# A change to a kernel

A Trainium2 kernel in raw Bass. Each change is traced through the code before it is run; then its result is given, and at the end why.

## The inputs

From the reference program:

~~~python
kernel_name = 'mk_xattn_seq_d4_seqx_r8_76f3bd'
~~~

The reference program's inputs, by name, type and shape:

~~~text
x: float32 [64, 64, 256]
ctx_2048: float32 [64, 64, 256]
mask_BxS2_ik0: int32 [64, 64]
mask_Bx1xSxS2_ff0: float32 [64, 1, 64, 64]
L0_xattn_q_w: float32 [256, 256]
L0_xattn_q_b: float32 [256]
L0_xattn_kv_w: float32 [256, 512]
L0_xattn_kv_b: float32 [512]
L0_xattn_out_w: float32 [256, 256]
L0_xattn_out_b: float32 [256]
L0_xattn_postnorm_w: float32 [256]
L0_xattn_mlp_w1: float32 [256, 1024]
L0_xattn_mlp_b1: float32 [1024]
L0_xattn_mlp_w2: float32 [1024, 256]
L0_xattn_mlp_b2: float32 [256]
L1_xattn_ln1_w: float32 [256]
L1_xattn_ln1_b: float32 [256]
L1_xattn_ln2_w: float32 [256]
L1_xattn_ln2_b: float32 [256]
L1_xattn_maa_x: float32 [256]
L1_xattn_maa_w1: float32 [256, 160]
L1_xattn_maa_w2: float32 [5, 32, 256]
L1_xattn_maa_stack: float32 [1, 5, 256]
L1_xattn_time_decay: float32 [256]
L1_xattn_td_w1: float32 [256, 64]
L1_xattn_td_w2: float32 [64, 256]
L1_xattn_u: float32 [32, 8, 1]
L1_xattn_Wr: float32 [256, 256]
L1_xattn_Wk: float32 [256, 256]
L1_xattn_Wv: float32 [256, 256]
L1_xattn_Wg: float32 [256, 256]
L1_xattn_Wo: float32 [256, 256]
L1_xattn_gn_w: float32 [256]
L1_xattn_gn_b: float32 [256]
L1_xattn_ffn_maa_k: float32 [256]
L1_xattn_ffn_maa_r: float32 [256]
L1_xattn_Wfk: float32 [256, 256]
L1_xattn_Wfr: float32 [256, 256]
L1_xattn_Wfv: float32 [256, 256]
L2_xattn_w_q: float32 [256, 256]
L2_xattn_w_k: float32 [256, 256]
L2_xattn_w_v: float32 [256, 256]
L2_xattn_w_o: float32 [256, 256]
L2_xattn_alpha: float32 []
L3_xattn_Wq: float32 [256, 256]
L3_xattn_bq: float32 [256]
L3_xattn_Wk: float32 [256, 64]
L3_xattn_bk: float32 [64]
L3_xattn_Wv: float32 [256, 64]
L3_xattn_bv: float32 [64]
L3_xattn_Wo: float32 [256, 256]
L3_xattn_bo: float32 [256]
L3_xattn_gamma: float32 [256]
L3_xattn_beta: float32 [256]
~~~

## The kernel

This version passes the check below. Parts that the changes do not touch are left out, as marked.

~~~python
import numpy as np
import concourse.bass as bass
from concourse import mybir
from concourse.alu_op_type import AluOpType as ALU
from contextlib import ExitStack
F32 = mybir.dt.float32
I32 = mybir.dt.int32
ACT = mybir.ActivationFunctionType
AXX = mybir.AxisListType.X
B, S, C = 64, 64, 256
P = 128
KT = C // P
NB = 4
NT = NB * S
TT = NT // P
STEPS = B // (2 * NB)
NCH = 8
J = 8
HT = P // J
HID = 4 * C
W0 = 16
W3 = 8
MASKED = -1.0e30
NEWTON = 4
GN = 3 + 2 + 2 + 3 * NEWTON
WEIGHTS_A = [("ident", P), ("q0", 2 * C), ("k0", 2 * C), ("v0", 2 * C), ("o0", 2 * C), ("vec", 64), ("fv", 2 * C), ("ones0", 48), ("ones3", 64), ("bv3", 64)]
WEIGHTS_B = [("w1", 2 * HID), ("w2", 8 * C),
# ... lines 28 to 32 left out
NAT = [("l2q", 2 * C), ("l2k", 2 * C), ("l2v", 2 * C), ("l2o", 2 * C)]
VEC = {}
# ... lines 35 to 39 left out
ROWS = ["kv_b", "out_b", "mlp_b2", "bo", "gamma", "beta"]
def chunks(layer):
    out = []
    for c in range(NCH + 2):
        out += [(f"score{layer}", c, 1.2)] if c < NCH else []
        out += [(f"turn{layer}", c - 1, 0.8)] if 1 <= c <= NCH else []
        out += [(f"value{layer}", c - 2, 1.2)] if c >= 2 else []
    return out
def scans():
    out = []
    for q in range(9):
        out += [("scan", q, 2)] if q < 8 else []
        out += [("sum", q - 1, 1)] if q >= 1 else []
    return out
FIRST = [("q0", 0, 2), ("k0", 0, 3.5), ("v0", 0, 3.5)] + chunks(0) + [("out0", 0, 1), ("norm0", 0, 3), ("zturn", 0, 3)] \
# ... lines 55 to 57 left out
SECOND = [("ruk", 0, 1)] + scans() \
# ... lines 59 to 61 left out
def weave(a, b):
    rows = []
    for half, ahead, stages in (a, b):
        whole, at = sum(s[2] for s in stages), 0.0
        for name, i, length in stages:
            rows.append((at / whole, half, ahead, name, i))
            at += length
    return [r[1:] for r in sorted(rows, key=lambda r: r[0])]
HEAD = [(0, 0, name, i) for name, i, _ in FIRST]
BODY = weave((0, 0, SECOND), (1, 0, FIRST)) + weave((0, 1, FIRST), (1, 0, SECOND))
TAIL = weave((0, 0, SECOND), (1, 0, FIRST)) + [(1, 0, name, i) for name, i, _ in SECOND]
class Step:
    def __init__(self, count, ahead):
        self.count, self.ahead = count, ahead
    def __mul__(self, k):
        return Step(self.count * k, self.ahead * k)
    def __add__(self, c):
        return self.count + (self.ahead + c) if self.ahead + c else self.count
def run(engine, stage):
    for half, ahead, name, i in HEAD:
        stage(name, i, half, ahead)
    with engine.Fori(0, STEPS - 1) as it:
        for half, ahead, name, i in BODY:
            stage(name, i, half, Step(it + half, ahead - half))
    for half, ahead, name, i in TAIL:
        stage(name, i, half, STEPS - 1)
def columns(table):
    at, out = 0, {}
    for name, width in table:
        out[name] = (at, width)
        at += width
    return out, at
def build(nc, h_d, x_d, mask_d, amask_d, s0_d, wa_d, wb_d, nat_d, rows_d, out_d):
# ... lines 95 to 97 left out
    with ExitStack() as ctx:
        def sb(name, shape, dt=F32):
            return ctx.enter_context(nc.sbuf_tensor(name, shape, dt))
        def sem(name):
            return ctx.enter_context(nc.semaphore(name))
        def sems(name):
            return [sem(f"{name}_{h}") for h in range(2)]
        def sbs(name, shape, dt=F32):
            return [sb(f"{name}_{h}", shape, dt) for h in range(2)]
        wa = sb("wa", [P, na])
        wb = sb("wb", [P, nb])
        def w(name, k=None):
            t, (at, n) = (wa, ca[name]) if name in ca else (wb, cb[name])
            v = t[:, at:at + n]
            return v if k is None else v.rearrange("p (k n) -> p k n", k=2)[:, k, :]
        ident = w("ident")
        vec0 = ca["vec"][0]
        def vec(name, k=0):
            c = vec0 + VEC[name][0] + k
            return wa[:, c:c + 1]
        w2 = w("w2").rearrange("p (m n) -> p m n", m=8)
        rows = sb("rows", [P, len(ROWS), C])
        def row(name, n):
            return rows[:, ROWS.index(name), :].unsqueeze(1).broadcast_to([P, n, C])
        m_qk = sb("m_qk", [P, 2, C])
        m_vo = sb("m_vo", [P, 2, C])
# ... lines 124 to 128 left out
        hT = sbs("hT", [P, KT, NB, 2 * S])
        xN = sbs("xN", [P, TT, C])
        mint = sbs("mint", [P, NB, S], I32)
        m0 = sbs("m0", [P, NB, 2 * S])
        m3 = sbs("m3", [P, NB, S])
        s0 = sbs("s0", [P, KT, NB, J])
        big = sbs("big", [P, 2560])
        att = sbs("att", [P, 3104])
        v0 = sbs("v0s", [P, NB, 8, 48])
        v3 = sbs("v3s", [P, NB, 2, 2, 32])
        xaT = sbs("xaT", [P, KT, NB, S + 1])
        sx = sbs("sx", [P, KT, NB, S])
        tA = sbs("tA", [P, KT, NT])
        th = sbs("th", [P, 2, NT])
        kS = sbs("kS", [P, KT, NT])
        vS = sbs("vS", [P, KT, NT])
# ... lines 145 to 158 left out
        rc = sbs("rc", [P, 2 * P])
# ... lines 160 to 162 left out
        ps = [[ctx.enter_context(nc.psum_tensor(f"ps{h}{k}", [P, 512], F32)) for k in range(4)] for h in range(2)]
        sc = [[a[:, 512 * i:512 * (i + 1)] for i in range(2)] for a in att]
        pt = [a[:, 1024:1536] for a in att]
        kT = [a[:, 1536:2560].rearrange("p (k b s) -> p k b s", k=2, b=NB) for a in att]
        kz3 = [a[:, 1536:2560].rearrange("p (b v s) -> p b v s", b=NB, v=4) for a in att]
        aB = [[a[:, 520 * i:520 * (i + 1)].rearrange("p (j b s) -> p j b s", j=2, b=NB) for i in range(2)] for a in att]
        st = [[a[:, 1040 + 520 * i:1560 + 520 * i].rearrange("p (j b s) -> p j b s", j=2, b=NB) for i in range(2)] for a in att]
        pd = [[a[:, 2080 + 512 * i:2592 + 512 * i].rearrange("p (j n) -> p j n", j=2) for i in range(2)] for a in att]
        qz = [a[:, 0:1024].rearrange("p (k b v s) -> p k b v s", k=2, v=2, b=NB) for a in big]
        q3T = [a[:, 0:512].rearrange("p (k n) -> p k n", k=2) for a in big]
# ... lines 173 to 178 left out
        tS = [x[0] for x in xm]
# ... lines 180 to 182 left out
        def flat(t):
            return t.rearrange("p k n -> p (k n)")
        def kn(bank):
            return bank[:, :].rearrange("p (k n) -> p k n", k=2)
# ... lines 187 to 193 left out
        s_ps, s_sb, s_mx, s_sub, s_exp = sems("s_ps"), sems("s_sb"), sems("s_mx"), sems("s_sub"), sems("s_exp")
        t_ps, t_sb, o_ps, o_rc, o_sb = sems("t_ps"), sems("t_sb"), sems("o_ps"), sems("o_rc"), sems("o_sb")
# ... lines 196 to 204 left out
        m1_ps, m1_sb, m2_ps, m2_mx, xm_ok = sems("m1_ps"), sems("m1_sb"), sems("m2_ps"), sems("m2_mx"), sems("xm_ok")
# ... lines 206 to 208 left out
        a0_ok, a_ok, sc_ok, pd_ok, rd_ps = sems("a0_ok"), sems("a_ok"), sems("sc_ok"), sems("pd_ok"), sems("rd_ps")
# ... lines 210 to 221 left out
        def _(sp):
            def load(n, h):
                b0 = n * (2 * NB) + h * NB
                sp.dma_start(hT[h][:, :, :, :], h_d[:, :, bass.ds(b0, NB), :]).then_inc(ld_h[h], 16)
                sp.dma_start(xN[h][:, :, :], x_d[:, bass.ds(n * (2 * TT) + h * TT, TT), :]).then_inc(ld_x[h], 16)
                sp.dma_start(mint[h][:, :, :], mask_d[bass.ds(b0, NB), :].unsqueeze(0).broadcast_to([P, NB, S])).then_inc(ld_m[h], 16)
                sp.dma_start(s0[h][:, :, :, :], s0_d[:, :, bass.ds(b0, NB), :]).then_inc(ld_s[h], 16)
            def load_mask(n, h):
                b0 = n * (2 * NB) + h * NB
                for d in range(2):
                    sp.dma_start(m3[h][64 * d:64 * d + 64, :, :],
                                 amask_d[bass.ds(b0, NB), :, :].rearrange("b q k -> q b k")).then_inc(ld_3[h], 16)
            def copy_v(h, q):
                m, jp = q // 4, q % 4
                for i in range(2):
                    src = vS[h][2 * jp + i::J, m, :].unsqueeze(1).broadcast_to([HT, J, NT])
                    sp.dma_start(vx[h][q % 3][:, i, :], src).then_inc(vx_ok[h][q % 3], 16)
            def stage(name, i, h, n):
                if name == "ruk":
                    sp.wait_ge(pk_sb[h], n * 6 + 3)
                    copy_v(h, 0)
                    sp.wait_ge(pk_ps[h], n * 6 + 5)
                    copy_v(h, 1)
                    sp.wait_ge(pk_ps[h], n * 6 + 6)
                    copy_v(h, 2)
                if name == "scan" and i + 3 < 8:
                    sp.wait_ge(a_ok[h], n * 8 + i + 1)
                    copy_v(h, i + 3)
                last = isinstance(n, int) and n == STEPS - 1
                if name == "q3" and not last:
                    sp.wait_ge(kv3_ps[h], n * 2 + 2)
                    load(n + 1, h)
                if name == "norm3":
                    if not last:
                        sp.wait_ge(s_sb[h], n * 16 + 16)
                        load_mask(n + 1, h)
                    sp.wait_ge(fin_ok[h], n * 4 + 4)
                    sp.dma_start(out_d[:, bass.ds(n * (2 * TT) + h * TT, TT), :], n5[h][:, :, :]).then_inc(st_out[h], 16)
            sp.dma_start(wa[:, :], wa_d).then_inc(ld_w, 16)
            load(0, 0)
            sp.dma_start(att[1][:, 0:nn], nat_d).then_inc(ld_nat, 16)
            sp.dma_start(rows[:, :, :], rows_d.unsqueeze(0).broadcast_to([P, len(ROWS), C])).then_inc(ld_rows, 16)
            sp.dma_start(wb[:, :], wb_d).then_inc(ld_wb, 16)
            load(0, 1)
# ... lines 266 to 271 left out
        def _(pe):
            mm = nc.tensor.matmul
            def dense_T(out, weight, rhs):
                for m in range(2):
                    for k in range(2):
                        last = mm(out[:, m, :], weight(k)[:, m * P:(m + 1) * P], rhs(k), start=(k == 0), stop=(k == 1))
                return last
            def dense_N(out, lhs, weight, ks=2, tiles=range(TT)):
                for t in tiles:
                    for k in range(ks):
                        last = mm(out[:, t, :], lhs(k, t), weight(k), start=(k == 0), stop=(k == ks - 1))
                return last
            def turn_rows(h, bank, src):
                for t in range(TT):
                    for k in range(KT):
                        last = nc.tensor.transpose(kn(ps[h][bank])[:, k, t * P:(t + 1) * P], src[:, t, k * P:(k + 1) * P], ident)
                last.then_inc(xt_ps[h], 1)
            def tok(t):
                return slice(t * P, (t + 1) * P)
            def chunk_scores(n, h, layer, c):
                at, pair, r = layer * NCH + c, c // 4, c % 4
                g = slice(32 * r, 32 * r + 32)
                out = ps[h][c % 2]
                if c >= 2:
                    pe.wait_ge(s_sb[h], n * 16 + at - 1)
                for i in range(2):
                    b = 2 * pair + i
                    for k in range(2):
                        if layer == 0:
                            last = mm(out[:, (2 * i + k) * P:(2 * i + k + 1) * P], qz[h][g, k, b, :, :].rearrange("p v s -> p (v s)"),
                                      kT[h][g, k, b, :], start=True, stop=True)
                        else:
                            last = mm(out[k * S:(k + 1) * S, i * 4 * S:(i + 1) * 4 * S], q3T[h][g, k, b * S:(b + 1) * S],
                                      kz3[h][g, b, :, :].rearrange("p v s -> p (v s)"), start=True, stop=True)
                last.then_inc(s_ps[h], 1)
            def chunk_turn(n, h, layer, c):
                at = layer * NCH + c
                pe.wait_ge(s_exp[h], n * 16 + at + 1)
                if c >= 1:
                    pe.wait_ge(t_sb[h], n * 16 + at)
                for i in range(4):
                    last = nc.tensor.transpose(ps[h][2][:, i * P:(i + 1) * P], sc[h][c % 2][:, i * P:(i + 1) * P], ident)
                last.then_inc(t_ps[h], 1)
            def chunk_values(n, h, layer, c):
                at, pair, r = layer * NCH + c, c // 4, c % 4
                pe.wait_ge(t_sb[h], n * 16 + at + 1)
                if c == 4:
                    pe.wait_ge(o_sb[h], n * 16 + at)
                g = slice(32 * r, 32 * r + 32)
                for i in range(2):
                    b = 2 * pair + i
                    if layer == 0:
                        for k in range(2):
                            for v in range(2):
                                j = 2 * i + k
                                mm(ps[h][3][g, j * S:(j + 1) * S], v0[h][:, b, 4 * k + r, 16 * v:16 * v + 32],
                                   pt[h][:, (2 * j + v) * S:(2 * j + v + 1) * S], start=(v == 0), stop=(v == 1))
                    else:
                        for v in range(2):
                            mm(ps[h][3][g, i * P:(i + 1) * P], v3[h][:, b, r % 2, v, :],
                               pt[h][:, (2 * i + v) * P:(2 * i + v + 1) * P], start=(v == 0), stop=(v == 1))
                for v in range(2):
                    if layer == 0:
                        ones, p_v = w("ones0")[:, 16 * v:16 * v + 32], pt[h].rearrange("p (j v s) -> p v j s", j=4, v=2)[:, v, :, :]
                    else:
                        ones, p_v = w("ones3")[:, 32 * v:32 * v + 32], pt[h].rearrange("p (i v n) -> p v i n", i=2, v=2)[:, v, :, :]
                    last = mm(ps[h][3][g, 2 * P:4 * P], ones, p_v, start=(v == 0), stop=(v == 1))
                last.then_inc(o_ps[h], 1)
            def gather(n, h, q):
                m, jp = q // 4, q % 4
                out = kn(ps[h][3])
                if q == 0:
                    pe.wait_ge(cv_ok[h], n + 1)
                    pe.wait_ge(pk_sb[h], n * 6 + 4)
                    for k in range(KT):
                        mm(out[:, k, :], w("perm"), cv[h][:, k, :], start=(k == 0), stop=False, skip_group_check=True)
                pe.wait_ge(pd_ok[h], n * 8 + q + 1)
                for i in range(2):
                    last = mm(out[32 * jp:32 * jp + 32, m, :], w("sumh")[:, 32 * i:32 * i + 32], pd[h][q % 2][:, i, :], start=False,
                              stop=(q == 7 and i == 1), skip_group_check=True)
                last.then_inc(rd_ps[h], 1)
            MIX_BANK = (0, 1, 3, 2, 0)
            UP_BANK = (0, 1, 3, 2)
            def stage(name, i, h, n):
                if name == "q0":
                    pe.wait_ge(ld_h[h], n * 16 + 16)
                    pe.wait_ge(free_ps[h], n + 1)
                    dense_T(kn(ps[h][0]), lambda k: w("q0", k), lambda k: hT[h][:, k, :, S:2 * S]).then_inc(qkv_ps[h], 1)
                elif name == "k0":
                    for m in range(2):
# ... lines 362 to 386 left out
                elif name == "out0":
                    pe.wait_ge(o_sb[h], n * 16 + NCH)
                    dense_N(kn(ps[h][1]), lambda k, t: tA[h][:, k, tok(t)], lambda k: w("o0", k)).then_inc(pr_ps[h], 1)
                elif name == "zturn":
                    pe.wait_ge(xh_ok[h], n * 4 + 1)
# ... lines 392 to 413 left out
                        for k in range(2):
                            last = mm(kn(ps[h][2])[0:wide, m, :], w("m1", k)[:, m * P:m * P + wide], tA[h][:, k, :], start=(k == 0), stop=(k == 1))
                    last.then_inc(m1_ps[h], 1)
                elif name == "mix2":
                    if i == 0:
                        pe.wait_ge(m1_sb[h], n + 1)
                    if i == 4:
                        pe.wait_ge(m2_mx[h], n * 5 + 1)
                    g = slice(32 * (i % 4), 32 * (i % 4) + 32)
                    for m in range(2):
                        last = mm(kn(ps[h][MIX_BANK[i]])[:, m, :], w("m2", i // 4)[g, m * P:(m + 1) * P], th[h][g, i // 4, :], start=True, stop=True)
                    last.then_inc(m2_ps[h], 1)
                elif name == "pk":
                    pe.wait_ge(xm_ok[h], n * 5 + 1)
                    pe.wait_ge(m2_mx[h], n * 5 + 2)
# ... lines 429 to 468 left out
                elif name == "outg":
                    pe.wait_ge(og_ok[h], n + 1)
                    dense_N(kn(ps[h][1]), lambda k, t: tA[h][:, k, tok(t)], lambda k: w("wo", k)).then_inc(pr_ps[h], 1)
                elif name == "cturn":
                    pe.wait_ge(xh_ok[h], n * 4 + 4)
                    turn_rows(h, 2, n3[h])
                elif name == "fk":
                    pe.wait_ge(ff_d[h], n * 2 + 1)
                    dense_T(kn(ps[h][0]), lambda k: w("fk", k), lambda k: tA[h][:, k, :]).then_inc(ff_ps[h], 1)
                elif name == "l2k":
                    dense_T(kn(ps[h][2]), lambda k: m_qk[:, k, :], lambda k: hT[h][:, k, :, 0:S]).then_inc(l2_ps[h], 1)
                elif name == "fr":
                    pe.wait_ge(ff_d[h], n * 2 + 2)
                    dense_N(kn(ps[h][3]), lambda k, t: th[h][:, k, tok(t)], lambda k: w("fr", k)).then_inc(ff_ps[h], 1)
                elif name == "l2v":
                    pe.wait_ge(ff_a[h], n * 2 + 1)
                    for b in range(NB):
                        g = slice(64 * (b % 2), 64 * (b % 2) + 64)
                        for k in range(2):
                            last = mm(kn(ps[h][0])[g, b // 2, :], hT[h][:, k, b, 0:S], m_vo[:, k, :], start=(k == 0), stop=(k == 1))
                    last.then_inc(l2_ps[h], 1)
                elif name == "fv":
                    pe.wait_ge(kk_ok[h], n + 1)
# ... lines 492 to 496 left out
                elif name == "l2s":
                    pe.wait_ge(xt_sb[h], n * 6 + 5)
                    pe.wait_ge(l2_sb[h], n * 3 + 1)
                    for b in range(NB):
                        g = slice(64 * (b % 2), 64 * (b % 2) + 64)
                        for k in range(2):
                            last = mm(ps[h][1][g, (b // 2) * S:(b // 2) * S + S], tA[h][:, k, b * S:(b + 1) * S], tS[h][:, k, b * S:(b + 1) * S],
                                      start=(k == 0), stop=(k == 1))
                    last.then_inc(l2_ps[h], 1)
                elif name == "l2p":
# ... lines 507 to 519 left out
                    last.then_inc(kv3_ps[h], 1)
                elif name == "v3":
                    for b in range(NB):
                        for e in range(2):
                            for k in range(2):
                                last = mm(ps[h][0][64 * e:64 * e + 64, b * 64:(b + 1) * 64], hT[h][:, k, b, 0:S], w("v3", k),
                                          start=(k == 0), stop=(k == 1))
                    last.then_inc(kv3_ps[h], 1)
                elif name == "x3turn":
                    pe.wait_ge(pr_sb[h], n * 6 + 5)
                    turn_rows(h, 3, n1[h])
                elif name == "q3":
                    pe.wait_ge(xt_sb[h], n * 6 + 6)
                    dense_T(kn(ps[h][2]), lambda k: w("q3", k), lambda k: tA[h][:, k, :]).then_inc(l2_ps[h], 1)
                elif name == "out3":
                    pe.wait_ge(o_sb[h], n * 16 + 2 * NCH)
                    dense_N(kn(ps[h][1]), lambda k, t: tA[h][:, k, tok(t)], lambda k: w("o3", k)).then_inc(pr_ps[h], 1)
            nat = att[1][:, 0:nn].rearrange("p (m k n) -> p m k n", m=4, k=2)
            pe.wait_ge(ld_nat, 16)
# ... lines 539 to 550 left out
        def _(act):
            A = nc.scalar.activation
            def seqs(v):
                return v.rearrange("p (b s) -> p b s", b=NB)
            def affine(h, bank, name_w, name_b, dst):
                for k in range(2):
                    last = A(dst(k), seqs(kn(ps[h][bank])[:, k, :]), ACT.Identity, bias=vec(name_b, k), scale=vec(name_w, k))
                last.then_inc(xt_sb[h], 1)
            def stage(name, i, h, n):
# ... lines 560 to 570 left out
                elif name in ("score0", "score1"):
                    at = n * 16 + int(name[-1]) * NCH
                    act.wait_ge(s_sub[h], at + i + 1)
                    A(sc[h][i % 2], sc[h][i % 2], ACT.Exp).then_inc(s_exp[h], 1)
                elif name in ("turn0", "turn1"):
                    at = n * 16 + int(name[-1]) * NCH
                    act.wait_ge(t_ps[h], at + i + 1)
                    if i >= 1:
                        act.wait_ge(o_ps[h], at + i)
                    A(pt[h], ps[h][2][:, :], ACT.Copy).then_inc(t_sb[h], 1)
                elif name == "norm0":
                    act.wait_ge(pr_sb[h], n * 6 + 1)
# ... lines 583 to 599 left out
                elif name == "mix1":
                    act.wait_ge(m1_ps[h], n + 1)
                    A(th[h][:, 0, :], kn(ps[h][2])[:, 0, :], ACT.Tanh)
                    A(th[h][0:32, 1, :], kn(ps[h][2])[0:32, 1, :], ACT.Tanh).then_inc(m1_sb[h], 1)
                elif name == "pk":
                    act.wait_ge(pk_ps[h], n * 6 + 1)
                    A(flat(kS[h]), ps[h][1][:, :], ACT.Copy).then_inc(pk_sb[h], 1)
                elif name == "pw1":
                    act.wait_ge(pk_ps[h], n * 6 + 2)
                    A(th[h][0:64, 0, :], kn(ps[h][3])[0:64, 0, :], ACT.Tanh).then_inc(pk_sb[h], 1)
                elif name == "pv":
                    act.wait_ge(pk_ps[h], n * 6 + 3)
                    A(flat(vS[h]), ps[h][2][:, :], ACT.Copy).then_inc(pk_sb[h], 1)
                elif name == "pw2":
                    act.wait_ge(pk_ps[h], n * 6 + 4)
# ... lines 615 to 622 left out
                elif name == "pr":
                    act.wait_ge(pk_ps[h], n * 6 + 5)
                    A(flat(rS[h]), ps[h][0][:, :], ACT.Copy).then_inc(pk_sb[h], 1)
                elif name == "pg":
                    act.wait_ge(pk_ps[h], n * 6 + 6)
                    A(flat(gs[h]), ps[h][1][:, :], ACT.Tanh, scale=0.5).then_inc(tg_ok[h], 1)
                elif name == "scan":
                    m, jp = i // 4, i % 4
                    if i == 0:
                        act.wait_ge(ld_s[h], n * 16 + 16)
                    if i >= 2:
                        act.wait_ge(sc_ok[h], n * 8 + i - 1)
                    A(aB[h][i % 2][:, :, :, 0], s0[h][:, m, :, 2 * jp:2 * jp + 2].rearrange("p b j -> p j b"), ACT.Copy).then_inc(a0_ok[h], 1)
                elif name == "oturn":
                    act.wait_ge(rd_ps[h], n * 8 + 8)
                    A(flat(oT[h]), ps[h][3][:, :], ACT.Copy).then_inc(ot_sb[h], 1)
                elif name == "gturn":
                    act.wait_ge(xt_ps[h], n * 6 + 3)
# ... lines 641 to 651 left out
                elif name == "l2k":
                    act.wait_ge(l2_ps[h], n * 5 + 1)
                    A(flat(tS[h]), ps[h][2][:, :], ACT.Copy).then_inc(l2_sb[h], 1)
                elif name == "l2v":
                    act.wait_ge(l2_ps[h], n * 5 + 2)
                    A(flat(uS[h]), ps[h][0][:, :], ACT.Copy).then_inc(l2_sb[h], 1)
                elif name == "x2turn":
                    act.wait_ge(xt_ps[h], n * 6 + 5)
                    A(flat(tA[h]), ps[h][3][:, :], ACT.Copy).then_inc(xt_sb[h], 1)
                elif name == "l2s":
                    act.wait_ge(l2_mx[h], n * 3 + 2)
# ... lines 663 to 668 left out
                elif name == "l2p":
                    act.wait_ge(l2_ps[h], n * 5 + 4)
                    A(ptb[h].rearrange("p t n -> p (t n)"), ps[h][0][:, 0:2 * P], ACT.Copy).then_inc(l2_sb[h], 1)
                elif name == "k3":
                    act.wait_ge(kv3_ps[h], n * 2 + 1)
# ... lines 674 to 676 left out
                elif name == "x3turn":
                    act.wait_ge(xt_ps[h], n * 6 + 6)
                    A(flat(tA[h]), ps[h][3][:, :], ACT.Copy).then_inc(xt_sb[h], 1)
                elif name == "q3":
                    act.wait_ge(l2_ps[h], n * 5 + 5)
# ... lines 682 to 689 left out
        def _(pool):
            G = nc.gpsimd
            def inverse_root(n, h, m, src, at):
                G.tensor_tensor(vtmp[h][:, :], src, eps[:, at:at + TT], ALU.add).then_inc(rs_a[h], 1)
                pool.wait_ge(rs_a[h], n * 4 + m + 1)
                G.tensor_tensor(rstd[h][:, :], vtmp[h][:, :], power[:, 0:TT], ALU.pow).then_inc(rs_b[h], 1)
            def shift(n, h, m):
                pool.wait_ge(xt_sb[h], n * 6 + 2 * (m + 1))
                G.tensor_tensor(sx[h][:, :, :, :].rearrange("p k b s -> p (k b) s"),
                                xaT[h][:, :, :, 0:S].rearrange("p k b s -> p (k b) s"),
                                xaT[h][:, :, :, 1:S + 1].rearrange("p k b s -> p (k b) s"), ALU.subtract).then_inc(sx_ok[h], 1)
            def stage(name, i, h, n):
                if name == "v0":
                    pool.wait_ge(ld_rows, 16)
                    pool.wait_ge(ld_x[h], n * 16 + 16)
                    G.tensor_tensor(n1[h][:, :, :], xN[h][:, :, :], row("out_b", TT), ALU.add).then_inc(res[h], 1)
                elif name == "norm0":
                    pool.wait_ge(sq_ok[h], n + 1)
                    inverse_root(n, h, 0, ssq[h][:, :], 0)
                elif name == "zturn":
                    G.tensor_tensor(n4[h][:, :, :], xN[h][:, :, :], row("mlp_b2", TT), ALU.add).then_inc(res[h], 1)
                elif name == "norm1":
                    pool.wait_ge(bn_b[h], n * 3 + 1)
                    inverse_root(n, h, 1, mv[h][:, :, 1], 2)
                elif name == "xturn":
                    shift(n, h, 0)
                elif name == "mix2":
                    pool.wait_ge(m2_mx[h], n * 5 + i + 1)
                    v = flat(xm[h][i]).rearrange("p (k s) -> p k s", s=S)
                    G.tensor_tensor(v, v, xaT[h][:, :, :, 1:S + 1].rearrange("p k b s -> p (k b) s"), ALU.add).then_inc(xm_ok[h], 1)
                elif name == "scan":
                    m = i // 4
                    pool.wait_ge(sc_ok[h], n * 8 + i + 1)
                    if i == 0:
                        pool.wait_ge(pk_sb[h], n * 6 + 5)
                    if i >= 2:
                        pool.wait_ge(rd_ps[h], n * 8 + i - 1)
                    r = rS[h][:, m, :].rearrange("p (b s) -> p b s", b=NB).unsqueeze(1).broadcast_to([P, 2, NB, S])
                    G.tensor_tensor(pd[h][i % 2].rearrange("p j (b s) -> p j b s", b=NB), st[h][i % 2][:, :, :, 0:S], r, ALU.mult).then_inc(pd_ok[h], 1)
                elif name == "gnorm":
                    pool.wait_ge(gn_d[h], n * GN + 3)
                    G.tensor_tensor(n3[h][:, :, :], n2[h][:, :, :], n2[h][:, :, :], ALU.mult).then_inc(gn_p[h], 1)
                elif name == "gturn":
                    pool.wait_ge(xt_sb[h], n * 6 + 3)
                    pool.wait_ge(pk_sb[h], n * 6 + 6)
                    G.tensor_tensor(tA[h][:, :, :], tA[h][:, :, :], gs[h][:, :, :], ALU.mult).then_inc(og_ok[h], 1)
                elif name == "norm2":
                    pool.wait_ge(bn_b[h], n * 3 + 2)
                    inverse_root(n, h, 2, mv[h][:, :, 1], 2)
                elif name == "cturn":
                    shift(n, h, 1)
                elif name == "fk":
                    pool.wait_ge(ff_a[h], n * 2 + 1)
                    G.tensor_tensor(kS[h][:, :, :], rS[h][:, :, :], rS[h][:, :, :], ALU.mult).then_inc(kk_ok[h], 1)
                elif name == "fv":
                    pool.wait_ge(pr_sb[h], n * 6 + 4)
                    G.tensor_tensor(n2[h][:, :, :], n3[h][:, :, :], n4[h][:, :, :], ALU.add).then_inc(x2_ok[h], 1)
                elif name == "l2o":
                    pool.wait_ge(pr_sb[h], n * 6 + 5)
                    G.tensor_tensor(n2[h][:, :, :], n1[h][:, :, :], row("bo", TT), ALU.add).then_inc(res[h], 1)
                elif name == "norm3":
                    pool.wait_ge(bn_b[h], n * 3 + 3)
                    inverse_root(n, h, 3, mv[h][:, :, 1], 0)
                    pool.wait_ge(fin_ok[h], n * 4 + 1)
                    pool.wait_ge(st_out[h], n * 16 + 16)
                    G.tensor_tensor(n4[h][:, :, :], n3[h][:, :, :], row("gamma", TT), ALU.mult).then_inc(fin_ok[h], 1)
                    pool.wait_ge(fin_ok[h], n * 4 + 2)
                    G.tensor_tensor(n5[h][:, :, :], n4[h][:, :, :], row("beta", TT), ALU.add).then_inc(fin_ok[h], 2)
            for h in halves:
                G.memset(wS[h][:, :, :, :], 0.0)
# ... lines 760 to 769 left out
        def _(dve):
            V = nc.vector
            def softmax_scores(n, h, layer, c):
                groups = 4 if layer == 0 else 8
                at = n * 16 + layer * NCH
                pair = c // 4
                dve.wait_ge(s_ps[h], at + c + 1)
                if c >= 2:
                    dve.wait_ge(t_ps[h], at + c - 1)
                if layer == 0:
                    m = m0[h][:, 2 * pair:2 * pair + 2, :].unsqueeze(2).broadcast_to([P, 2, 2, 2 * S])
                else:
                    m = m3[h][:, 2 * pair:2 * pair + 2, :].unsqueeze(2).broadcast_to([P, 2, 4, S])
                k = groups // 2
                V.tensor_tensor(sc[h][c % 2].rearrange("p (b k s) -> p b k s", b=2, k=k),
                                ps[h][c % 2][:, :].rearrange("p (b k s) -> p b k s", b=2, k=k), m, ALU.add).then_inc(s_sb[h], 1)
                dve.wait_ge(s_sb[h], at + c + 1)
                V.tensor_reduce(mx[h][:, c % 2, 0:groups], sc[h][c % 2].rearrange("p (g k) -> p g k", g=groups), AXX, ALU.max).then_inc(s_mx[h], 1)
                dve.wait_ge(s_mx[h], at + c + 1)
                v = sc[h][c % 2].rearrange("p (g k) -> p g k", g=groups)
                V.tensor_tensor(v, v, mx[h][:, c % 2, 0:groups].unsqueeze(2).broadcast_to([P, groups, 512 // groups]), ALU.subtract).then_inc(s_sub[h], 1)
            def divide(n, h, layer, pair):
                at = n * 16 + layer * NCH + 4 * pair + 4
                dve.wait_ge(o_ps[h], at)
                V.reciprocal(rc[h][:, :], ps[h][3][:, 2 * P:4 * P]).then_inc(o_rc[h], 4)
                dve.wait_ge(o_rc[h], at)
                V.tensor_tensor(tA[h][:, :, pair * P:(pair + 1) * P].rearrange("p k (b s) -> p b k s", b=2),
                                ps[h][3][:, 0:2 * P].rearrange("p (b k s) -> p b k s", b=2, k=2),
                                rc[h][:, :].rearrange("p (b k s) -> p b k s", b=2, k=2), ALU.mult).then_inc(o_sb[h], 4)
            def layer_stats(n, h, m, src):
                for t in range(TT):
                    last = V.bn_stats(bns[h][:, t, :], src[:, t, :])
                last.then_inc(bn_a[h], 1)
                stats = n * 3 + m + 1
                dve.wait_ge(set_pool, 2)
                dve.wait_ge(bn_a[h], stats)
                for t in range(TT):
                    last = V.bn_aggr(mv[h][:, t, :], bns[h][:, t, :])
                last.then_inc(bn_b[h], 1)
            def layer_norm(n, h, m, dst, src):
                dve.wait_ge(rs_b[h], n * 4 + m + 1)
                for t in range(TT):
                    last = V.tensor_scalar(dst[:, t, :], src[:, t, :], mv[h][:, t, 0:1], rstd[h][:, t:t + 1], ALU.subtract, ALU.mult)
                return last
            def chain(n, h, k, ins):
                ins.then_inc(gn_d[h], 1)
                dve.wait_ge(gn_d[h], n * GN + k)
            def inverse_root(n, h, k, y, v, t):
                chain(n, h, k, V.tensor_scalar(t.bitcast(I32), v.bitcast(I32), 1, None, ALU.logical_shift_right))
                chain(n, h, k + 1, V.tensor_scalar(y.bitcast(I32), t.bitcast(I32), -1.0, float(0x5F3759DF), ALU.mult, ALU.add))
                for s in range(NEWTON):
                    chain(n, h, k + 2 + 3 * s, V.tensor_tensor(t, y, y, ALU.mult))
                    chain(n, h, k + 3 + 3 * s, V.scalar_tensor_tensor(t, t, -0.5, v, ALU.mult, ALU.mult))
                    chain(n, h, k + 4 + 3 * s, V.scalar_tensor_tensor(y, t, 1.5, y, ALU.add, ALU.mult))
            def stage(name, i, h, n):
                if name == "k0":
                    dve.wait_ge(ld_m[h], n * 16 + 16)
                    V.tensor_scalar(m0[h][:, :, 0:S], mint[h][:, :, :], 0.0, MASKED, ALU.is_equal, ALU.mult).then_inc(m0_ok[h], 1)
                elif name == "v0":
                    for j in range(2):
# ... lines 830 to 842 left out
                elif name == "norm0":
                    dve.wait_ge(pr_ps[h], n * 6 + 1)
                    dve.wait_ge(res[h], n * 3 + 1)
                    V.tensor_tensor(n1[h][:, :, :], kn(ps[h][1]), n1[h][:, :, :], ALU.add).then_inc(pr_sb[h], 1)
                    dve.wait_ge(rs_b[h], n * 4 + 1)
                    for t in range(TT):
# ... lines 849 to 949 left out
                elif name == "norm3":
                    dve.wait_ge(pr_ps[h], n * 6 + 6)
                    dve.wait_ge(res[h], n * 3 + 3)
                    V.tensor_tensor(n1[h][:, :, :], kn(ps[h][1]), n2[h][:, :, :], ALU.add).then_inc(pr_sb[h], 1)
                    dve.wait_ge(pr_sb[h], n * 6 + 6)
                    layer_stats(n, h, 2, n1[h])
# ... lines 956 to 971 left out
            V.tensor_copy(flat(m_qk[:, :, :]), ps[1][0][:, :])
            V.tensor_scalar(flat(m_vo[:, :, :]), ps[1][1][:, :], vec("alpha"), None, ALU.mult).then_inc(set_m, 1)
            run(dve, stage)
def pack(weights, table):
    return np.concatenate([weights[name] for name, _ in table], axis=1)
def kernel(**inputs):
# ... lines 978 to 982 left out
    L0, L1, L2, L3 = ({k[len(p):]: v for k, v in a.items() if k.startswith(p)}
                      for p in ("L0_xattn_", "L1_xattn_", "L2_xattn_", "L3_xattn_"))
    def fold(m):
        tiles = -(-m.shape[0] // P)
        m = np.concatenate([m, np.zeros((tiles * P - m.shape[0], m.shape[1]), f)])
        return m.reshape(tiles, P, -1).transpose(1, 0, 2).reshape(P, -1)
    def cols(v):
        return v.reshape(-1, P).T
    p = np.arange(P)
    tile = np.arange(2)[:, None]
    q3 = ((p % 64 // 8 * 4 + tile * 2 + p // 64) * 8 + p % 8).reshape(-1)
    kvw = L0["kv_w"].reshape(C, C, 2)
    kvb = L0["kv_b"].reshape(C, 2)
    head = p // J
    same = (head[:, None] == head[None, :]).astype(f)
    weights = {
        "ident": np.eye(P, dtype=f), "q0": fold(L0["q_w"]), "k0": fold(kvw[:, :, 0]), "v0": fold(kvw[:, :, 1]),
        "o0": fold(L0["out_w"]), "w1": fold(L0["mlp_w1"]), "w2": fold(L0["mlp_w2"]),
        "m1": fold(L1["maa_w1"]), "m2": fold(L1["maa_w2"].reshape(5 * 32, C)),
        "td1": fold(L1["td_w1"]), "td2": fold(L1["td_w2"]),
        "wk": fold(L1["Wk"].T), "wv": fold(L1["Wv"].T), "wr": fold(L1["Wr"].T), "wg": fold(L1["Wg"].T),
        "wo": fold(L1["Wo"].T), "fk": fold(L1["Wfk"].T), "fr": fold(L1["Wfr"].T), "fv": fold(L1["Wfv"].T),
        "q3": fold(L3["Wq"][:, q3]), "k3": fold(np.concatenate([L3["Wk"], L3["Wk"]], axis=1)), "v3": fold(L3["Wv"]),
        "o3": fold(L3["Wo"][q3]),
        "l2q": fold(L2["w_q"]), "l2k": fold(L2["w_k"]), "l2v": fold(L2["w_v"]), "l2o": fold(L2["w_o"].T),
        "ones3": (2 * np.arange(2)[None, :, None] + p[:, None, None] // S == (np.arange(32) // W3)[None, None, :]).astype(f).reshape(P, -1),
        "ones0": np.broadcast_to((np.arange(48) // W0 != 1).astype(f), (P, 48)),
# ... lines 1010 to 1036 left out
    args = [nc.dram_tensor(f"in_{k}", v.shape, mybir.dt.from_np(v.dtype), kind="ExternalInput").ap() for k, v in arrays.items()]
    out = nc.dram_tensor("result", (P, B * S // P, C), F32, kind="ExternalOutput").ap()
# ... lines 1039 to 1042 left out
~~~

## The check

Each version is built for the chip and then run in the instruction-level simulator with its race detector on. The run must end, and the outputs must be finite and agree with the reference within bounds. A version can fail by a data race, a semaphore race, a deadlock, NaN or inf, wrong values, a read of memory that it has not written, or a refusal by the build. The simulator fills memory that was never written with NaN and refuses most reads of bytes that still belong to an earlier tile.

## Change 1, to the kernel above

~~~diff
--- before.py
+++ after.py
@@ -234,7 +234,7 @@
             def copy_v(h, q):
                 m, jp = q // 4, q % 4
                 for i in range(2):
-                    src = vS[h][2 * jp + i::J, m, :].unsqueeze(1).broadcast_to([HT, J, NT])
+                    src = vS[h][jp + 4 * i::J, m, :].unsqueeze(1).broadcast_to([HT, J, NT])
                     sp.dma_start(vx[h][q % 3][:, i, :], src).then_inc(vx_ok[h][q % 3], 16)
             def stage(name, i, h, n):
                 if name == "ruk":
@@ -289,19 +289,21 @@
             def tok(t):
                 return slice(t * P, (t + 1) * P)
             def chunk_scores(n, h, layer, c):
-                at, pair, r = layer * NCH + c, c // 4, c % 4
-                g = slice(32 * r, 32 * r + 32)
+                at, b = layer * NCH + c, c // 2
                 out = ps[h][c % 2]
                 if c >= 2:
                     pe.wait_ge(s_sb[h], n * 16 + at - 1)
-                for i in range(2):
-                    b = 2 * pair + i
-                    for k in range(2):
-                        if layer == 0:
-                            last = mm(out[:, (2 * i + k) * P:(2 * i + k + 1) * P], qz[h][g, k, b, :, :].rearrange("p v s -> p (v s)"),
-                                      kT[h][g, k, b, :], start=True, stop=True)
-                        else:
-                            last = mm(out[k * S:(k + 1) * S, i * 4 * S:(i + 1) * 4 * S], q3T[h][g, k, b * S:(b + 1) * S],
+                if layer == 0:
+                    for r in range(4):
+                        g = slice(32 * r, 32 * r + 32)
+                        last = mm(out[:, r * P:(r + 1) * P], qz[h][g, c % 2, b, :, :].rearrange("p v s -> p (v s)"),
+                                  kT[h][g, c % 2, b, :], start=True, stop=True)
+                else:
+                    for k in range(2):
+                        for u in range(2):
+                            r = 2 * (c % 2) + u
+                            g = slice(32 * r, 32 * r + 32)
+                            last = mm(out[k * S:(k + 1) * S, u * 4 * S:(u + 1) * 4 * S], q3T[h][g, k, b * S:(b + 1) * S],
                                       kz3[h][g, b, :, :].rearrange("p v s -> p (v s)"), start=True, stop=True)
                 last.then_inc(s_ps[h], 1)
             def chunk_turn(n, h, layer, c):
@@ -313,29 +315,24 @@
                     last = nc.tensor.transpose(ps[h][2][:, i * P:(i + 1) * P], sc[h][c % 2][:, i * P:(i + 1) * P], ident)
                 last.then_inc(t_ps[h], 1)
             def chunk_values(n, h, layer, c):
-                at, pair, r = layer * NCH + c, c // 4, c % 4
+                at, b = layer * NCH + c, c // 2
                 pe.wait_ge(t_sb[h], n * 16 + at + 1)
                 if c == 4:
                     pe.wait_ge(o_sb[h], n * 16 + at)
-                g = slice(32 * r, 32 * r + 32)
-                for i in range(2):
-                    b = 2 * pair + i
-                    if layer == 0:
-                        for k in range(2):
-                            for v in range(2):
-                                j = 2 * i + k
-                                mm(ps[h][3][g, j * S:(j + 1) * S], v0[h][:, b, 4 * k + r, 16 * v:16 * v + 32],
-                                   pt[h][:, (2 * j + v) * S:(2 * j + v + 1) * S], start=(v == 0), stop=(v == 1))
-                    else:
-                        for v in range(2):
-                            mm(ps[h][3][g, i * P:(i + 1) * P], v3[h][:, b, r % 2, v, :],
-                               pt[h][:, (2 * i + v) * P:(2 * i + v + 1) * P], start=(v == 0), stop=(v == 1))
-                for v in range(2):
-                    if layer == 0:
-                        ones, p_v = w("ones0")[:, 16 * v:16 * v + 32], pt[h].rearrange("p (j v s) -> p v j s", j=4, v=2)[:, v, :, :]
-                    else:
-                        ones, p_v = w("ones3")[:, 32 * v:32 * v + 32], pt[h].rearrange("p (i v n) -> p v i n", i=2, v=2)[:, v, :, :]
-                    last = mm(ps[h][3][g, 2 * P:4 * P], ones, p_v, start=(v == 0), stop=(v == 1))
+                for sums in range(2):
+                    for v in range(2):
+                        if layer == 0:
+                            for r in range(4):
+                                o = 2 * P * sums + (c % 4) * S
+                                values = w("ones0")[:, 16 * v:16 * v + 32] if sums else v0[h][:, b, 4 * (c % 2) + r, 16 * v:16 * v + 32]
+                                last = mm(ps[h][3][32 * r:32 * r + 32, o:o + S], values,
+                                          pt[h][:, (2 * r + v) * S:(2 * r + v + 1) * S], start=(v == 0), stop=(v == 1))
+                        else:
+                            for u in range(2):
+                                r, o = 2 * (c % 2) + u, 2 * P * sums + (b % 2) * P
+                                values = w("ones3")[:, 32 * v:32 * v + 32] if sums else v3[h][:, b, u, v, :]
+                                last = mm(ps[h][3][32 * r:32 * r + 32, o:o + P], values,
+                                          pt[h][:, (2 * u + v) * P:(2 * u + v + 1) * P], start=(v == 0), stop=(v == 1))
                 last.then_inc(o_ps[h], 1)
             def gather(n, h, q):
                 m, jp = q // 4, q % 4
@@ -347,9 +344,11 @@
                         mm(out[:, k, :], w("perm"), cv[h][:, k, :], start=(k == 0), stop=False, skip_group_check=True)
                 pe.wait_ge(pd_ok[h], n * 8 + q + 1)
                 for i in range(2):
-                    last = mm(out[32 * jp:32 * jp + 32, m, :], w("sumh")[:, 32 * i:32 * i + 32], pd[h][q % 2][:, i, :], start=False,
-                              stop=(q == 7 and i == 1), skip_group_check=True)
+                    g = (jp + 4 * i) // 2
+                    last = mm(out[32 * g:32 * g + 32, m, :], w("sumh")[:, 32 * (jp % 2):32 * (jp % 2) + 32], pd[h][q % 2][:, i, :], start=False,
+                              stop=(q == 7), skip_group_check=True)
                 last.then_inc(rd_ps[h], 1)
+            SIDE_BY_SIDE = ((0, 0), (0, 1), (1, 0), (1, 1))
             MIX_BANK = (0, 1, 3, 2, 0)
             UP_BANK = (0, 1, 3, 2)
             def stage(name, i, h, n):
@@ -414,15 +413,17 @@
                         for k in range(2):
                             last = mm(kn(ps[h][2])[0:wide, m, :], w("m1", k)[:, m * P:m * P + wide], tA[h][:, k, :], start=(k == 0), stop=(k == 1))
                     last.then_inc(m1_ps[h], 1)
-                elif name == "mix2":
+                elif name == "mix2" and i in (0, 4):
                     if i == 0:
                         pe.wait_ge(m1_sb[h], n + 1)
-                    if i == 4:
+                    else:
                         pe.wait_ge(m2_mx[h], n * 5 + 1)
-                    g = slice(32 * (i % 4), 32 * (i % 4) + 32)
                     for m in range(2):
-                        last = mm(kn(ps[h][MIX_BANK[i]])[:, m, :], w("m2", i // 4)[g, m * P:(m + 1) * P], th[h][g, i // 4, :], start=True, stop=True)
-                    last.then_inc(m2_ps[h], 1)
+                        for f in range(i, min(i + 4, 5)):
+                            g = slice(32 * (f % 4), 32 * (f % 4) + 32)
+                            last = mm(kn(ps[h][MIX_BANK[f]])[:, m, :], w("m2", f // 4)[g, m * P:(m + 1) * P], th[h][g, f // 4, :], start=True, stop=True)
+                            if m == 1:
+                                last.then_inc(m2_ps[h], 1)
                 elif name == "pk":
                     pe.wait_ge(xm_ok[h], n * 5 + 1)
                     pe.wait_ge(m2_mx[h], n * 5 + 2)
@@ -482,10 +483,10 @@
                     dense_N(kn(ps[h][3]), lambda k, t: th[h][:, k, tok(t)], lambda k: w("fr", k)).then_inc(ff_ps[h], 1)
                 elif name == "l2v":
                     pe.wait_ge(ff_a[h], n * 2 + 1)
-                    for b in range(NB):
-                        g = slice(64 * (b % 2), 64 * (b % 2) + 64)
-                        for k in range(2):
-                            last = mm(kn(ps[h][0])[g, b // 2, :], hT[h][:, k, b, 0:S], m_vo[:, k, :], start=(k == 0), stop=(k == 1))
+                    for t in range(TT):
+                        for k, e in SIDE_BY_SIDE:
+                            b, g = 2 * t + e, slice(64 * e, 64 * e + 64)
+                            last = mm(kn(ps[h][0])[g, t, :], hT[h][:, k, b, 0:S], m_vo[:, k, :], start=(k == 0), stop=(k == 1))
                     last.then_inc(l2_ps[h], 1)
                 elif name == "fv":
                     pe.wait_ge(kk_ok[h], n + 1)
@@ -497,10 +498,10 @@
                 elif name == "l2s":
                     pe.wait_ge(xt_sb[h], n * 6 + 5)
                     pe.wait_ge(l2_sb[h], n * 3 + 1)
-                    for b in range(NB):
-                        g = slice(64 * (b % 2), 64 * (b % 2) + 64)
-                        for k in range(2):
-                            last = mm(ps[h][1][g, (b // 2) * S:(b // 2) * S + S], tA[h][:, k, b * S:(b + 1) * S], tS[h][:, k, b * S:(b + 1) * S],
+                    for t in range(TT):
+                        for k, e in SIDE_BY_SIDE:
+                            b, g = 2 * t + e, slice(64 * e, 64 * e + 64)
+                            last = mm(ps[h][1][g, t * S:(t + 1) * S], tA[h][:, k, b * S:(b + 1) * S], tS[h][:, k, b * S:(b + 1) * S],
                                       start=(k == 0), stop=(k == 1))
                     last.then_inc(l2_ps[h], 1)
                 elif name == "l2p":
@@ -520,10 +521,9 @@
                     last.then_inc(kv3_ps[h], 1)
                 elif name == "v3":
                     for b in range(NB):
-                        for e in range(2):
-                            for k in range(2):
-                                last = mm(ps[h][0][64 * e:64 * e + 64, b * 64:(b + 1) * 64], hT[h][:, k, b, 0:S], w("v3", k),
-                                          start=(k == 0), stop=(k == 1))
+                        for k, e in SIDE_BY_SIDE:
+                            last = mm(ps[h][0][64 * e:64 * e + 64, b * 64:(b + 1) * 64], hT[h][:, k, b, 0:S], w("v3", k),
+                                      start=(k == 0), stop=(k == 1))
                     last.then_inc(kv3_ps[h], 1)
                 elif name == "x3turn":
                     pe.wait_ge(pr_sb[h], n * 6 + 5)
@@ -632,7 +632,7 @@
                         act.wait_ge(ld_s[h], n * 16 + 16)
                     if i >= 2:
                         act.wait_ge(sc_ok[h], n * 8 + i - 1)
-                    A(aB[h][i % 2][:, :, :, 0], s0[h][:, m, :, 2 * jp:2 * jp + 2].rearrange("p b j -> p j b"), ACT.Copy).then_inc(a0_ok[h], 1)
+                    A(aB[h][i % 2][:, :, :, 0], s0[h][:, m, :, jp::4].rearrange("p b j -> p j b"), ACT.Copy).then_inc(a0_ok[h], 1)
                 elif name == "oturn":
                     act.wait_ge(rd_ps[h], n * 8 + 8)
                     A(flat(oT[h]), ps[h][3][:, :], ACT.Copy).then_inc(ot_sb[h], 1)
@@ -772,17 +772,15 @@
             def softmax_scores(n, h, layer, c):
                 groups = 4 if layer == 0 else 8
                 at = n * 16 + layer * NCH
-                pair = c // 4
                 dve.wait_ge(s_ps[h], at + c + 1)
                 if c >= 2:
                     dve.wait_ge(t_ps[h], at + c - 1)
                 if layer == 0:
-                    m = m0[h][:, 2 * pair:2 * pair + 2, :].unsqueeze(2).broadcast_to([P, 2, 2, 2 * S])
+                    m = m0[h][:, c // 2, :].unsqueeze(1).broadcast_to([P, groups, 2 * S])
                 else:
-                    m = m3[h][:, 2 * pair:2 * pair + 2, :].unsqueeze(2).broadcast_to([P, 2, 4, S])
-                k = groups // 2
-                V.tensor_tensor(sc[h][c % 2].rearrange("p (b k s) -> p b k s", b=2, k=k),
-                                ps[h][c % 2][:, :].rearrange("p (b k s) -> p b k s", b=2, k=k), m, ALU.add).then_inc(s_sb[h], 1)
+                    m = m3[h][:, c // 2, :].unsqueeze(1).broadcast_to([P, groups, S])
+                    V.tensor_tensor(sc[h][c % 2].rearrange("p (g s) -> p g s", g=groups),
+                                ps[h][c % 2][:, :].rearrange("p (g s) -> p g s", g=groups), m, ALU.add).then_inc(s_sb[h], 1)
                 dve.wait_ge(s_sb[h], at + c + 1)
                 V.tensor_reduce(mx[h][:, c % 2, 0:groups], sc[h][c % 2].rearrange("p (g k) -> p g k", g=groups), AXX, ALU.max).then_inc(s_mx[h], 1)
                 dve.wait_ge(s_mx[h], at + c + 1)
~~~

### Trace

1. Hunks in order.
- `copy_v`: the source rows become `jp + 4 * i::J`. It touches `vS`, `vx` and `vx_ok`.
- `chunk_scores`: a chunk is now one batch `b = c // 2`. Layer 0 does four `r` for one `k = c % 2`; layer 1 does two `r` for both `k`. It writes banks `ps[h][0]` and `ps[h][1]` and increments `s_ps`.
- `chunk_values`: same regrouping, into bank `ps[h][3]`, with `o_ps`.
- `gather`: quadrant `g = (jp + 4 * i) // 2`, `sumh` block `jp % 2`, `stop=(q == 7)`.
- `SIDE_BY_SIDE` is added.
- `mix2` on the PE: only trips 0 and 4 issue, with `m2_ps` incremented per `f`.
- `l2v`, `l2s`, `v3`: the order of `k` and `e` is swapped.
- ScalarE `scan`: `s0` columns `jp::4`.
- `softmax_scores`: `pair` is gone, the mask view changes, and the indentation of the add changes. It touches `sc`, `m0`, `m3`, `s_sb`.

2. `copy_v`, `s0` and `gather` together. Formerly head slot j was `2 * jp + i`, with i in 0..1. Now j is `jp + 4 * i`. For q=0, `copy_v` takes rows 0::8 and 4::8, and `jp::4` over J=8 gives columns 0 and 4. For q=3 these are 3 and 7 in both. `gather` formerly sent j to quadrant `jp` = j//2 and block `i` = j%2. Now g = j//2, and block `jp % 2` equals j%2 because 4i is even. For q=3, i=1: j=7, g=3, block 1. The three agree. The VectorE part of `scan` is left out, so its use of j cannot be checked here.

3. `gather` flags. The only start is the `perm` product at q=0, and all `sumh` products use `start=False`. Quadrants 0 and 2 are written for q=0, and every quadrant gets two jp values over four trips (jp 0,1 and i=0 give g=0; jp 2,3 give g=1; i=1 gives 2 and 3). Totals match the old ones. `rd_ps` still rises by one per q.

4. `chunk_scores`, layer 0. Is each (b, k, r) covered once? c=0 gives b=0,k=0 with r=0..3; c=1 gives b=0,k=1; c=4 gives b=2,k=0; c=7 gives b=3,k=1. That is 32 products over the four output slots of 128 columns, 512 fp32, one bank. Shapes stay 32 rows by 128. Four different row groups now write one bank back to back. The Trainium skill's PSUM page says that two TensorE writes from different row tiles into one bank and quadrant collide on the chip if they overlap. Earlier, one chunk used one row group only. Whether the check's simulator reports it, the Trainium skill does not say; this remains a possible fault.

5. `chunk_scores`, layer 1. c=0: b=0, r=0,1; c=1: b=0, r=2,3; c=7: b=3, r=2,3. Slot u holds 256 columns, and output half `k * S` is 64 rows. Coverage is complete; again two row groups share a bank.

6. `chunk_values`, layer 0. Old columns for batch b, half k were `(2 * i + k) * S` with i = b%2. New `(c % 4) * S` with c = 2b+k gives 2(b%2)+k. Equal. The `v0` index `4 * (c % 2) + r` matches `4 * k + r`. `pt` block `2 * r + v` fits score slot r. Sums go to 256 + (c%4)*64, and `divide` reads columns 256..511 after four chunks. Does a start wipe an open group? Within quadrant r, v=0 then v=1 follow with no other start in that quadrant, since each `r` writes only its own quadrant. Closed groups may lose their bits without losing data.

7. `chunk_values`, layer 1. c=0 writes quadrants 0,1 and c=1 quadrants 2,3, columns (b%2)*128. `v3[..., u, v, :]` equals the old `r % 2`, because r%2 = u. After c=3 all four quadrants and both column blocks are written, so `divide` at pair 0 reads complete data. `o_ps` is still one per chunk, and the wait at c=4 on `o_sb` still covers reuse of bank 3.

8. PE `mix2`. Trip 0 waits `m1_sb` and issues f=0..3 into banks 0,1,3,2; trip 4 gives f=4 into bank 0 after `m2_mx >= 5n+1`. `m2_ps` gets 4+1 = 5 per step, as before, each increment on the m=1 product of its own f, whose m=0 product came earlier on the in-order PE. Trips 1..3 match no other name. `f` is local. This holds.

9. `l2v`, `l2s`, `v3`. `SIDE_BY_SIDE` runs (0,0),(0,1),(1,0),(1,1), so e=0 and e=1 use quadrants 0-1 and 2-3, and neither start touches the other's bits. Each group finishes before the next t or b starts in those quadrants. Values are unchanged.

10. `softmax_scores`, traced by indentation. After `else:` come both `m = m3[h]...` and, at the same depth, `V.tensor_tensor(...).then_inc(s_sb[h], 1)`. Is the add executed for layer 0? With `layer == 0` the branch only sets `m = m0[...]` and leaves. So nothing is added, nothing is written to `sc[h][c % 2]`, and `s_sb` does not move. The next line is unconditional: `dve.wait_ge(s_sb[h], at + c + 1)`.

11. First trip: HEAD runs FIRST for h=0, n=0, with `score0` c=0. `at` = 0, so VectorE waits for `s_sb[0] >= 1`. Who else can increment `s_sb`? In the printed code only this add does. PE waits on it (`n * 16 + at - 1`) and SP waits on `n * 16 + 16`. In the passing version the count came from 8 chunks in layer 0 and 8 in layer 1, exactly the 16 per step those waits use, so no left-out line can supply further increments without upsetting them. The only other source, layer 1's add, stands later on this same VectorE queue, behind the blocked wait.

12. Consequences. VectorE stops at c=0. ScalarE waits `s_sub >= 1` for its Exp, PE at `turn0` waits `s_exp >= 1`, and at c=2 it would wait `s_sb >= 1`. None can release VectorE. The reduce that would read unwritten `sc` is behind the wait, so a NaN read is never reached. The missing mask would also give wrong values, but later still.

13. Weighing. The stall at the first layer-0 chunk is certain on every schedule. The shared bank between row groups in step 4 is only possible in this check, though it would be met about as early. The operands of the new views are legal, so nothing printed points to a build refusal. The forecast is a hang on `s_sb[0] >= 1`.

Verdict before the run: it deadlocks (chance of passing: 2 in 100).

### Result

The version failed with a data race.

~~~text
PsumBankConflict: PSUM bank conflict (core 0): PE WRITE(ps00) and the earlier PE WRITE(ps00) both use PSUM bank 0, partitions 0-31, and nothing orders them: the earlier instruction is PE instruction #25 and engine PE is only synchronized with PE instructions through #24. PSUM collision: two Tensor Engine matmuls from different row tiles (stationary operands at SBUF partitions 0 and 32, tiling mode 32x128) write the same PSUM bank quadrant (partitions 0-127 and 0-127) without ordering. The PE array runs different row tiles of one tiling mode concurrently; on trn2 this is NRT error 1004 (PSUM_COLLISION) at 4 or more fp32 columns per matmul and silently wrong sums at 1-2 columns.
Prior Instruction I-345 :  PE Matmult wait:S[v0_sb_0]>=2 out=[dt.float32@ps00_set:[[512, 128], [1, 128]]] in=[dt.float32@att_0_set+1536:[[3104, 32], [1, 128]], dt.float32@big_0_set:[[2560, 32], [1, 128]]] start_tensor_calc=True stop_tensor_calc=True tile_size=(32, 128) tile_position=(0, 0) 
Current Instruction I-346 :  PE Matmult out=[dt.float32@ps00_set+128:[[512, 128], [1, 128]]] in=[dt.float32@att_0_set+100864:[[3104, 32], [1, 128]], dt.float32@big_0_set+81920:[[2560, 32], [1, 128]]] start_tensor_calc=True stop_tensor_calc=True tile_size=(32, 128) tile_position=(32, 0) 
~~~

## Trying a fix

Step 4 found it: I-345 (r=0, partition 0) and I-346 (r=1, partition 32) are row tiles writing ps00; PE is synchronized only through #24, short of #25. Completion waits between row groups are needed, also in step 5's layer 1. Step 10's misplaced add is mended too.

~~~diff
--- before.py
+++ after.py
@@ -193,4 +193,5 @@
         q0_sb, v0_sb, k0_sb = sems("q0_sb"), sems("v0_sb"), sems("k0_sb")
         s_ps, s_sb, s_mx, s_sub, s_exp = sems("s_ps"), sems("s_sb"), sems("s_mx"), sems("s_sub"), sems("s_exp")
+        s_row = sems("s_row")
         t_ps, t_sb, o_ps, o_rc, o_sb = sems("t_ps"), sems("t_sb"), sems("o_ps"), sems("o_rc"), sems("o_sb")
         m0_ok = sems("m0_ok")
@@ -297,11 +298,17 @@
                     for r in range(4):
                         g = slice(32 * r, 32 * r + 32)
+                        if r >= 1:
+                            last.then_inc(s_row[h], 1)
+                            pe.wait_ge(s_row[h], n * 32 + (3 * c + r))
                         last = mm(out[:, r * P:(r + 1) * P], qz[h][g, c % 2, b, :, :].rearrange("p v s -> p (v s)"),
                                   kT[h][g, c % 2, b, :], start=True, stop=True)
                 else:
-                    for k in range(2):
-                        for u in range(2):
-                            r = 2 * (c % 2) + u
-                            g = slice(32 * r, 32 * r + 32)
+                    for u in range(2):
+                        r = 2 * (c % 2) + u
+                        g = slice(32 * r, 32 * r + 32)
+                        if u == 1:
+                            last.then_inc(s_row[h], 1)
+                            pe.wait_ge(s_row[h], n * 32 + (3 * NCH + c + 1))
+                        for k in range(2):
                             last = mm(out[k * S:(k + 1) * S, u * 4 * S:(u + 1) * 4 * S], q3T[h][g, k, b * S:(b + 1) * S],
                                       kz3[h][g, b, :, :].rearrange("p v s -> p (v s)"), start=True, stop=True)
@@ -780,5 +787,5 @@
                 else:
                     m = m3[h][:, c // 2, :].unsqueeze(1).broadcast_to([P, groups, S])
-                    V.tensor_tensor(sc[h][c % 2].rearrange("p (g s) -> p g s", g=groups),
+                V.tensor_tensor(sc[h][c % 2].rearrange("p (g s) -> p g s", g=groups),
                                 ps[h][c % 2][:, :].rearrange("p (g s) -> p g s", g=groups), m, ALU.add).then_inc(s_sb[h], 1)
                 dve.wait_ge(s_sb[h], at + c + 1)
~~~

Every change of row group inside a score bank now waits for the previous product's completion. `s_row` rises three times per layer-0 chunk and once per layer-1 chunk, 32 per step, matching the waits; `s_ps` still rises once. The dedented add serves both layers, so `s_sb` reaches 16. Risks are the two extra semaphores and left-out uses of the regrouped heads or banks. A pass is likely. Chance of passing: 80 in 100.

The patched version passed the check.

The pass bears out the added order between row groups and shows no further fault under this check; the patched version was not run on a chip. It cures the fault. The overlap of row groups within a score chunk is given up, while batch chunks and the regrouped value products stay. The layer 1 waits and the dedented add were not tested alone, so neither is proven separately by the run.

## Why change 1 failed

By the Trainium skill's PSUM page, different row tiles of one tiling mode must not write one bank and quadrant unordered. Disjoint columns do not help: the message's two outputs, at `ps00_set` and `ps00_set+128`, share no column. Before change 1, `r = c % 4` was taken once per chunk, so all products of a chunk shared one row group. The next chunk used the other bank, and from `c = 2` on the wait on `s_sb` ordered a bank's reuse within the layer.

A chip would be harmed: the page reports error 1004 from 4 fp32 columns per matmul, and here there are 128.

The trace in hindsight. Step 4 reached the place and the rule, then called it "a possible fault". Nothing lies between r=0 and r=1, so the unordered pair exists on every schedule. Step 13 then called it "only possible in this check" and ranked it below the stall.

The printed order shows otherwise. At c=0 the PE skips the `c >= 2` wait and issues the products, and `s_ps` is incremented only on the last one. VectorE first waits for `s_ps`, and only then reaches the wait on `s_sb`. The conflict therefore comes before the stall.

Steps 10 to 12 read the printed indentation correctly. That hang was never seen in a run: the conflict stopped the first simulation, and the patched version has the add after the branch.

To carry over. Rank such a pair ahead of a stall that lies behind the semaphore its own last matmul increments.
